# A change to a kernel

A Trainium2 kernel in raw Bass. Each change is traced through the code before it is run; then its result is given, and at the end why.

## The inputs

The reference program's inputs, by name, type and shape:

~~~text
x: float32 [2, 1024, 256]
ctx_1024: float32 [2, 77, 256]
L0_attn_ln_w: float32 [256]
L0_attn_ln_b: float32 [256]
L0_attn_in_proj_w: float32 [1160, 256]
L0_attn_conv_w: float32 [640, 1, 4]
L0_attn_conv_b: float32 [640]
L0_attn_dt_bias: float32 [8]
L0_attn_A_log: float32 [8]
L0_attn_D_skip: float32 [8]
L0_attn_norm_w: float32 [512]
L0_attn_out_proj_w: float32 [256, 512]
L0_ffn_gate_w: float32 [64, 256]
L0_ffn_gate_b: float32 [64]
L0_ffn_w1: float32 [64, 176, 256]
L0_ffn_w2: float32 [64, 256, 176]
L0_ffn_w3: float32 [64, 176, 256]
L0_ffn_ws1: float32 [352, 256]
L0_ffn_ws2: float32 [256, 352]
L0_ffn_ws3: float32 [352, 256]
~~~

## The kernel

This version passes the check below. Parts that the changes do not touch are left out, as marked.

~~~python
from contextlib import ExitStack
import numpy as np
import concourse.bass as bass
from concourse import mybir
F32 = mybir.dt.float32
I32 = mybir.dt.int32
U32 = mybir.dt.uint32
BF16 = mybir.dt.bfloat16
ALU = mybir.AluOpType
ACT = mybir.ActivationFunctionType
AX = mybir.AxisListType
P = 128
TOKENS, D = 2048, 256
SEQ = 1024
KD = D // P
TILES = 4
GROUP = TILES * P
GROUPS = TOKENS // GROUP
INNER, STATE, HEADS, HEAD = 512, 64, 8, 64
CONV_DIM, TAPS = INNER + 2 * STATE, 4
CB = CONV_DIM // P
PROJ = 2 * INNER + 2 * STATE + HEADS
CTX = 77
EXPERTS, TOP, CAP, FF = 64, 6, 128, 176
# ... lines 25 to 27 left out
RING, BUF = 8, 4
FIRST, DEEP = TOP, 6
# ... lines 30 to 32 left out
LAST = GROUPS - 1
# ... lines 34 to 39 left out
C_ID, C_LE, C_LT, C_ONE, C_IOTA, C_TOK, C_CARRY, C_PART, C_KEY = 0, 128, 256, 384, 512, 576, 592, 596, 600
C_ALL = C_KEY + EXPERTS
KEY = 2 * EXPERTS * CAP
def constants():
    c = np.zeros((P, C_ALL), np.float32)
    i = np.arange(P)
# ... lines 46 to 49 left out
    c[:, C_IOTA:C_IOTA + EXPERTS] = np.arange(EXPERTS)[None, :]
    c[:, C_TOK:C_TOK + TOKENS // P] = i[:, None] + P * np.arange(TOKENS // P)[None, :]
    c[:, C_CARRY:C_CARRY + GROUPS] = (np.arange(GROUPS) * GROUP % SEQ != 0)[None, :]
# ... lines 53 to 62 stand in the diff
    def of(self, g, k=None):
        return (g * self.per + (self.per if k is None else k)) * self.unit
# ... lines 65 to 76 stand in the diff
    TH = TILES * HEADS
    FILLS = 2 * TILES + 2 * TILES + 1
    LIST = FIRST + EXPERTS + RING
    FULL_GROUPS = 2
    SAFE = FULL_GROUPS * GROUP
    with ExitStack() as ctx:
        def sb(name, shape, dt=F32):
            return ctx.enter_context(nc.sbuf_tensor(name, shape, dt))
        def signal(name, per, unit=1, ahead=0):
            return Signal(nc, ctx, name, per, unit, ahead)
        bank = [ctx.enter_context(nc.psum_tensor(f"bank{i}", [P, 512], F32)) for i in range(8)]
        A, B, C, DD = bank[0:2], bank[2:4], bank[4:6], bank[6:8]
        cs = sb("cs", [P, C_ALL])
        ident, le, lt, ones = (cs[:, c:c + P] for c in (C_ID, C_LE, C_LT, C_ONE))
# ... lines 91 to 97 stand in the diff
        conv_b_s = sb("conv_b_s", [P, CB])
        rows8_s = sb("rows8_s", [P, 2, HEADS])
        neg_a = sb("neg_a", [P, HEADS])
        skip_w_s = sb("skip_w_s", [P, INNER // P])
        skip_diag = sb("skip_diag", [P, INNER // P, P])
        norm_w_s = sb("norm_w_s", [P, INNER // P])
        w_out_s = sb("w_out_s", [P, INNER // P, D])
        gate_s = sb("gate_s", [P, KD, EXPERTS])
# ... lines 106 to 124 left out
        dt_v, dt_abs, dt_u, dt_den, dt_s, dt_q, dt_p, dt_relu = (
            sb(f"dt_{n}", [P, TH]) for n in ("v", "abs", "u", "den", "s", "q", "p", "relu"))
        dt = sb("dt", [P, TILES, HEADS])
        a_s = sb("a_s", [P, TILES, HEADS])
# ... lines 129 to 131 left out
        cum = sb("cum", [P, TILES, HEADS])
        to_end = sb("to_end", [P, TILES, HEADS])
# ... lines 134 to 142 stand in the diff
        state = sb("state", [2 * STATE, TILES + 1, WIDE])
        y_off = sb("y_off", [P, TILES, INNER])
# ... lines 145 to 148 left out
        x1 = sb("x1", [P, TILES, D])
# ... lines 150 to 165 left out
        counts = sb("counts", [P, TILES + 1, EXPERTS], BF16)
# ... lines 167 to 172 left out
        e_num = sb("e_num", [EXPERTS, 6])
        e_hot = sb("e_hot", [EXPERTS, EXPERTS])
        f_hot = sb("f_hot", [EXPERTS, FIRST])
        e_blank = sb("e_blank", [1, RING])
        e_list_i = sb("e_list_i", [1, LIST + 1], I32)
# ... lines 178 to 195 left out
        yo = over(zs, 0, [P, RING, D])
        def up_weights(q, k, n):
            lo = k * W_UP + n * P
            return w_ring[q][:, lo:lo + (P if n < 2 else W_UP - 2 * P)]
# ... lines 200 to 206 stand in the diff
        s_second = signal("s_second", TILES, 16)
        s_zero = signal("s_zero", 4)
# ... lines 209 to 238 left out
        s_xs = signal("s_xs", TILES)
        s_btok = signal("s_btok", 1)
# ... lines 241 to 253 stand in the diff
        m_y = signal("m_y", TILES)
        m_off = signal("m_off", 2 * TILES)
# ... lines 256 to 287 left out
        s_elg = signal("s_elg", TILES)
# ... lines 289 to 295 left out
        m_rank = signal("m_rank", TILES)
        s_fits = signal("s_fits", 2 * TILES)
# ... lines 298 to 308 left out
        m_cnt = signal("m_cnt", 3)
        s_elist = signal("s_elist", 5)
# ... lines 311 to 330 left out
        def per_head(ap):
            return ap.rearrange("p (h c) -> p h c", h=HEADS)
        def half_heads(ap):
            return ap.rearrange("p (h c) -> p h c", h=HALF)
        def half_bank(banks, t):
            return banks[t // 2][:, t % 2 * D:(t % 2 + 1) * D]
        def score(t):
            return C[t // 2][:, t % 2 * P:t % 2 * P + CTX]
# ... lines 339 to 345 stand in the diff
            for g in range(LAST):
                scan(g)
                tail_and_front(g, g + 1)
            finale(LAST)
        def turned(g, t):
            return (DD if g == LAST and t < 2 else B)[t % 2]
# ... lines 352 to 355 left out
        def pair_end(t):
            return t // 2 * 2 + 2
# ... lines 358 to 364 left out
            def of(self, sig, back=0):
                n = self.j + 1 - back
                return n * sig.per * sig.unit if self.turn is None else (self.turn * RING + n) * (sig.per * sig.unit)
# ... lines 368 to 397 left out
        def _(sp):
# ... lines 399 to 404 left out
            load_x(0)
            sp.dma_start(cs[:], cst).then_inc(s_const.sem, 16)
# ... lines 407 to 413 stand in the diff
            sp.dma_start(ws3_s[:], ws3).then_inc(s_shared.sem, 16)
            for n, (lo, hi) in enumerate(SB):
                sp.dma_start(ws2_s[0:hi - lo, n, :], ws2[lo:hi, :]).then_inc(s_shared.sem, 16)
            def fill_rows(lo, hi):
                sp.dma_start(rows_dram[lo * CAP:hi * CAP].rearrange("(n p) w -> p n w", p=P),
                             blank[:].unsqueeze(1).to_broadcast([P, hi - lo, ROW])).then_inc(s_table.sem, 16)
            def fill_sum(lo, hi):
                sp.dma_start(acc[lo * P:hi * P].rearrange("(n p) d -> p n d", p=P),
                             blank[:, 0:D].unsqueeze(1).to_broadcast([P, hi - lo, D])).then_inc(s_second.sem, 16)
            def move_c(g):
                sp.wait_ge(s_conv.sem, s_conv.of(g))
                if g:
                    sp.wait_ge(m_g.sem, m_g.of(g - 1))
# ... lines 427 to 432 stand in the diff
            def scan(g):
# ... lines 434 to 437 left out
                sp.dma_start(ctx_s[:], ctx_in[g]).then_inc(ctx_loaded.sem, 16)
                sp.dma_start(ctx_t_s[:], ctx_t[g]).then_inc(ctx_loaded.sem, 16)
                if g:
# ... lines 441 to 454 stand in the diff
                if g == 0:
# ... lines 456 to 462 left out
                if g == 1:
# ... lines 464 to 470 stand in the diff
            def entry(at):
# ... lines 472 to 479 left out
            sp.wait_ge(m_y.sem, m_y.of(LAST))
            for q in range(FIRST):
                load_expert(q, full[q])
            sp.wait_ge(t_yg.sem, t_yg.of(LAST))
            sp.wait_ge(s_sumsq.sem, s_sumsq.of(LAST))
# ... lines 485 to 488 left out
            sp.wait_ge(s_elist.sem, s_elist.of(0))
# ... lines 490 to 531 left out
        def _(pool):
# ... lines 533 to 623 left out
            def add_early(step):
                rows, index, b = yo[:, step.slot(), :], tab_s[:, step.slot(), :], step.odd()
# ... lines 626 to 673 left out
            def add_rows(step):
                rows, index, b = yo[:, step.slot(-1), :], tab_s[:, step.slot(-1), :], step.odd(-1)
# ... lines 676 to 697 left out
        def _(act):
            act.wait_ge(s_early.sem, s_early.of(0))
            act.activation(neg_a[:], rows8_s[:, 1, :], ACT.Exp).then_inc(s_exp_a.sem, 1)
            def channels(g):
                for t in range(TILES):
# ... lines 703 to 705 left out
                    for k in range(KD):
                        ins = act.activation(xnt[:, k, t * P:(t + 1) * P], DD[t % 2][:, k * P:(k + 1) * P],
# ... lines 708 to 730 left out
            def token_major(g):
                for t in range(TILES):
# ... lines 733 to 735 left out
                    act.activation(xs[:, t, :], DD[t % 2][:], ACT.Copy).then_inc(s_xs.sem, 1)
# ... lines 737 to 739 left out
                act.activation(b_tok[:].rearrange("p t n -> p (t n)"), C[0][:, 0:TILES * STATE], ACT.Copy).then_inc(s_btok.sem, 1)
# ... lines 741 to 751 left out
            def scan(g):
# ... lines 753 to 756 left out
                for half in range(2):
                    side = slice(half * STATE, (half + 1) * STATE)
# ... lines 759 to 769 stand in the diff
                        act.wait_ge(s_drop.sem, s_drop.of(g, 2 * t + half + 1))
                        pair = m_s[:, t, half * (HEADS // 2):(half + 1) * (HEADS // 2), :]
                        act.activation(pair, pair, ACT.Exp, scale=-1.0).then_inc(s_decay.sem, 1)
# ... lines 773 to 784 left out
            def rows_to_score(g, tiles=ALL):
                for t in tiles:
# ... lines 787 to 789 left out
                    act.activation(xl_t[:, t % 2].rearrange("p k c -> p (k c)"), turned(g, t)[:, 0:D], ACT.Copy).then_inc(s_xlt.sem, 1)
# ... lines 791 to 900 left out
        def _(dve):
# ... lines 902 to 961 left out
            def dt_after(g):
                dve.wait_ge(s_u.sem, s_u.of(g))
                dve.tensor_scalar(dt_den[:], dt_u[:], 2.0, None, ALU.add).then_inc(s_sq.sem, 1)
                dve.wait_ge(s_sq.sem, s_sq.of(g, 1))
                dve.reciprocal(dt_den[:], dt_den[:]).then_inc(s_sq.sem, 1)
                dve.wait_ge(s_sq.sem, s_sq.of(g, 2))
                dve.tensor_tensor(dt_s[:], dt_u[:], dt_den[:], ALU.mult).then_inc(s_sq.sem, 1)
                dve.wait_ge(s_sq.sem, s_sq.of(g, 3))
                dve.tensor_tensor(dt_q[:], dt_s[:], dt_s[:], ALU.mult).then_inc(s_sq.sem, 1)
                dve.wait_ge(s_sq.sem, s_sq.of(g))
                dve.tensor_scalar(dt_p[:], dt_q[:], ATANH[0], None, ALU.mult).then_inc(s_poly.sem, 1)
                for n, c in enumerate(ATANH[1:]):
                    dve.wait_ge(s_poly.sem, s_poly.of(g, n + 1))
                    dve.scalar_tensor_tensor(out=dt_p[:], in0=dt_p[:], scalar=c, in1=dt_q[:],
                                             op0=ALU.add, op1=ALU.mult).then_inc(s_poly.sem, 1)
                dve.wait_ge(s_poly.sem, s_poly.of(g, len(ATANH)))
                dve.scalar_tensor_tensor(out=dt_p[:], in0=dt_p[:], scalar=1.0, in1=dt_s[:],
                                         op0=ALU.add, op1=ALU.mult).then_inc(s_poly.sem, 1)
                dve.wait_ge(s_poly.sem, s_poly.of(g))
                dve.wait_ge(s_dtv.sem, s_dtv.of(g))
                dve.scalar_tensor_tensor(out=dt[:].rearrange(flat), in0=dt_p[:], scalar=2.0,
                                         in1=dt_relu[:], op0=ALU.mult, op1=ALU.add).then_inc(s_dt.sem, 1)
                dve.wait_ge(s_dt.sem, s_dt.of(g, 1))
                if g == 0:
                    dve.wait_ge(s_wout.sem, s_wout.of(0))
                dve.tensor_tensor(a_s[:], dt[:], neg_a[:].unsqueeze(1).to_broadcast([P, TILES, HEADS]),
                                  ALU.mult).then_inc(s_dt.sem, 1)
# ... lines 989 to 995 left out
            def front(g):
# ... lines 997 to 1001 left out
                dve.wait_ge(s_weights.sem, s_weights.of(0))
# ... lines 1003 to 1007 left out
                for c in range(INNER // P):
                    dve.tensor_scalar(skip_diag[:, c, :], ident, skip_w_s[:, c:c + 1], None, ALU.mult).then_inc(s_diag.sem, 1)
                dve.tensor_copy(lt_b[:], lt).then_inc(s_small.sem, 1)
                dve.tensor_copy(ones_b[:], ones).then_inc(s_small.sem, 1)
# ... lines 1012 to 1014 left out
                first_apply(1)
# ... lines 1016 to 1043 stand in the diff
                if g * GROUP % SEQ == 0:
                    dve.memset(state[:, 0, :], 0.0).then_inc(s_state.sem, 1)
# ... lines 1046 to 1048 left out
                dve.tensor_tensor(gm[:], C[0][:].rearrange("p (t l) -> p t l", t=TILES),
                                  le.unsqueeze(1).to_broadcast([P, TILES, P]), ALU.mult).then_inc(s_gm.sem, 1)
                dve.wait_ge(s_gm.sem, s_gm.of(g))
                inputs(g)
            def masked_decay(g, t):
                dve.wait_ge(s_decay.sem, s_decay.of(g, 2 * t + 2))
                dve.tensor_tensor(m_s[:, t], m_s[:, t],
                                  gm[:, t, :].unsqueeze(1).to_broadcast([P, HEADS, P]), ALU.mult).then_inc(s_m.sem, 1)
            def next_state(g, t):
                dve.wait_ge(m_state.sem, m_state.of(g, 2 * t + 2))
                dve.wait_ge(s_sdec.sem, s_sdec.of(g, t + 1))
                dve.tensor_tensor(state[:, t + 1, :], C[1][:, 0:WIDE], state[:, t + 1, :], ALU.add).then_inc(s_state.sem, 1)
# ... lines 1061 to 1140 left out
            def choose(g, tiles=ALL):
# ... lines 1142 to 1164 left out
                if tiles[0] == 0:
                    if g:
                        dve.wait_ge(s_counts.sem, s_counts.of(g - 1))
                    dve.tensor_copy(counts[:, 0, :], counts[:, TILES, :]).then_inc(s_counts.sem, 1)
                for t in tiles:
                    dve.wait_ge(s_chosen.sem, s_chosen.of(g, t + 1))
                    dve.wait_ge(s_counts.sem, s_counts.of(g, t + 1))
                    dve.tensor_tensor(counts[:, t + 1, :], counts[:, t, :], chosen[:, t, :], ALU.add).then_inc(s_counts.sem, 1)
            def shared_mult(g, n):
                lo, hi = SB[n]
                dve.wait_ge(m_s3.sem, m_s3.of(g, n + 1))
                dve.wait_ge(s_hs.sem, s_hs.of(g, n + 1))
                dve.tensor_tensor(hs[0:hi - lo, n, :], shared_banks(g, n)[1][0:hi - lo, :], hs[0:hi - lo, n, :],
# ... lines 1178 to 1185 stand in the diff
                                             in1=cs[:, C_KEY:C_KEY + EXPERTS], op0=ALU.mult, op1=ALU.add).then_inc(s_fits.sem, 1)
                for t in tiles:
                    dve.wait_ge(s_fits.sem, s_fits.of(g, 2 * t + 2))
# ... lines 1189 to 1192 left out
                for t in tiles:
                    dve.wait_ge(s_order.sem, s_order.of(g, t + 1))
                    dve.tensor_scalar(slot_i[:, g % 2, t, :], top_key[:, t, :], -1.0, float(KEY), ALU.mult, ALU.add).then_inc(s_slot.sem, 1)
            def layer_out(g, tiles):
                for t in tiles:
# ... lines 1198 to 1201 left out
                    dve.tensor_tensor(o_s[:, t, :], half_bank(C, t % 2), x2[:, t, :], ALU.add).then_inc(s_o.sem, 1)
            active, e_rank = e_num[:, 1:2], e_num[:, 2:3]
            is_full, f_rank, is_early = e_num[:, 3:4], e_num[:, 4:5], e_num[:, 5:6]
            def full_flags():
                dve.wait_ge(m_full.sem, m_full.of(0, 1))
                dve.tensor_scalar(is_full, C[1][0:EXPERTS, 0:1], float(CAP), None, ALU.is_ge).then_inc(s_full.sem, 1)
            def full_order():
                dve.wait_ge(m_full.sem, m_full.of(0, 2))
                dve.tensor_copy(f_rank, C[1][0:EXPERTS, 1:2]).then_inc(s_full.sem, 1)
                dve.wait_ge(s_full.sem, s_full.of(0, 2))
                dve.tensor_scalar(is_early, f_rank, float(FIRST), is_full, ALU.is_lt, ALU.mult).then_inc(s_full.sem, 1)
                dve.tensor_scalar(f_hot[:], cs[0:EXPERTS, C_IOTA:C_IOTA + FIRST], f_rank, is_full,
                                  ALU.is_equal, ALU.mult).then_inc(s_full.sem, 1)
            def full_list():
                dve.wait_ge(m_full.sem, m_full.of(0, 3))
                dve.tensor_scalar(e_list_i[:, 0:FIRST], C[1][0:1, 0:FIRST], float(EXPERTS), None, ALU.add).then_inc(s_full.sem, 1)
            def first_counts():
                dve.wait_ge(m_cnt.sem, m_cnt.of(0, 1))
                dve.wait_ge(s_full.sem, s_full.of(0, 3))
                dve.tensor_scalar(active, C[0][0:EXPERTS, 0:1], 1.0, is_early, ALU.min, ALU.subtract).then_inc(s_elist.sem, 1)
            def active_order():
                dve.wait_ge(m_cnt.sem, m_cnt.of(0, 2))
                dve.tensor_copy(e_rank, C[0][0:EXPERTS, 1:2]).then_inc(s_elist.sem, 1)
                dve.wait_ge(s_elist.sem, s_elist.of(0, 2))
                dve.tensor_scalar(e_hot[:], cs[0:EXPERTS, C_IOTA:C_IOTA + EXPERTS], e_rank, active,
                                  ALU.is_equal, ALU.mult).then_inc(s_elist.sem, 1)
            def active_list():
                dve.wait_ge(m_cnt.sem, m_cnt.of(0, 3))
                dve.tensor_scalar(e_list_i[:, FIRST:FIRST + EXPERTS], C[0][0:1, P:P + EXPERTS], float(EXPERTS), None,
                                  ALU.add).then_inc(s_elist.sem, 1)
                dve.tensor_scalar(e_list_i[:, LIST:], C[0][0:1, 2:3], float(FIRST), None,
                                  ALU.add).then_inc(s_elist.sem, 1)
            def tail_and_front(g, f):
                halo(f)
                conv_taps(f, 0)
                conv_taps(f, 1)
# ... lines 1238 to 1248 left out
                if g + 2 < GROUPS:
                    first_apply(g + 2)
                conv_taps(f, 3)
# ... lines 1252 to 1263 stand in the diff
                dve.wait_ge(xb_in[q].sem, step.round(xb_in[q]))
                dve.tensor_copy(weight[:, q:q + 1], xb[q][:, bass.ds(e + D, 1)]).then_inc(s_wt.sem, 1)
# ... lines 1266 to 1355 left out
            dve.wait_ge(s_elist.sem, s_elist.of(0))
# ... lines 1357 to 1359 left out
        def _(pe):
            def blocks(src, dst, n):
                for k in range(n):
                    ins = pe.transpose(dst[:, k * P:(k + 1) * P], src[:, k * P:(k + 1) * P], ident)
                return ins
            def turn_in(g):
                if g == 0:
                    pe.wait_ge(s_const.sem, s_const.of(0))
# ... lines 1368 to 1374 stand in the diff
            def project_z(g, tiles=range(TILES)):
                if g == 0:
                    pe.wait_ge(s_weights.sem, s_weights.of(0))
                for t in tiles:
# ... lines 1379 to 1384 left out
                    for k in range(KD):
                        ins = pe.matmul(DD[t % 2][:], xnt[:, k, t * P:(t + 1) * P], w_in_s[:, k, 0:INNER],
                                        start=(k == 0), stop=(k == KD - 1))
                    ins.then_inc(m_z.sem, 1)
            def project_x(g, c):
# ... lines 1390 to 1395 left out
                for k in range(KD):
                    ins = pe.matmul(DD[c % 2][:], w_in_s[:, k, INNER + c * P:INNER + (c + 1) * P],
                                    xnt[:, k, :], start=(k == 0), stop=(k == KD - 1))
                ins.then_inc(m_x.sem, 1)
            def project_dt(g):
                pe.wait_ge(s_raw.sem, s_raw.of(g, CB - 1))
                for t in range(TILES):
                    for k in range(KD):
                        ins = pe.matmul(DD[1][:, t * HEADS:(t + 1) * HEADS], xnt[:, k, t * P:(t + 1) * P],
                                        w_in_s[:, k, PROJ - HEADS:], start=(k == 0), stop=(k == KD - 1))
                ins.then_inc(m_dt.sem, 1)
            def token_major(g):
                pe.wait_ge(s_z.sem, s_z.of(g))
                for t in range(TILES):
                    if t == 0:
                        pe.wait_ge(s_conv.sem, s_conv.of(g, CB - 1))
                    if t >= 2:
                        pe.wait_ge(s_xs.sem, s_xs.of(g, t - 1))
                    for c in range(INNER // P):
                        ins = pe.transpose(DD[t % 2][:, c * P:(c + 1) * P], conv[:, c, t * P:(t + 1) * P], ident)
                    ins.then_inc(t_x.sem, 1)
                pe.wait_ge(s_conv.sem, s_conv.of(g))
                if g:
                    pe.wait_ge(s_fits.sem, s_fits.of(g - 1))
                for t in range(TILES):
                    ins = pe.transpose(C[0][:, t * STATE:(t + 1) * STATE], conv[0:STATE, CB - 1, t * P:(t + 1) * P],
                                       ident[0:STATE, 0:STATE])
                ins.then_inc(t_b.sem, 1)
            def front(g):
                turn_in(g)
                for c in range(CB):
# ... lines 1427 to 1459 stand in the diff
                    pe.wait_ge(s_hs.sem, s_hs.of(g - 1))
                if t:
                    pe.wait_ge(s_yoff.sem, s_yoff.of(g, 2 * t))
                for half, c_rows in enumerate((c_t[:, t * P:(t + 1) * P], conv[STATE:P, CB - 1, t * P:(t + 1) * P])):
                    pe.matmul(half_bank(A[half:half + 1], t % 2), c_rows, state[half * STATE:(half + 1) * STATE, t, :],
                              start=True, stop=True).then_inc(m_off.sem, 1)
            def new_state(g, t):
# ... lines 1467 to 1471 left out
                for half in range(2):
                    pe.matmul(C[1][half * STATE:(half + 1) * STATE, 0:WIDE], b_tok[:, t, :],
                              xdec[:, t, half * WIDE:(half + 1) * WIDE], start=True, stop=True).then_inc(m_state.sem, 1)
# ... lines 1475 to 1484 left out
            def heads_out(g, t):
                pe.wait_ge(s_m.sem, s_m.of(g, t + 1))
                pe.wait_ge(s_xdt.sem, s_xdt.of(g, t + 1))
                for h in range(HEADS):
                    ins = pe.matmul(B[t % 2][:, h * HEAD:(h + 1) * HEAD], m_s[:, t, h, :],
# ... lines 1490 to 1504 stand in the diff
                    if t == TILES - 2:
                        turn_in(g + 1)
# ... lines 1507 to 1513 stand in the diff
            def project_out(g, t):
# ... lines 1515 to 1519 left out
                for k in range(INNER // P):
                    ins = pe.matmul(half_bank(A, t), yg_t[:, t % 2, k, :], w_out_s[:, k, :],
                                    start=(k == 0), stop=(k == INNER // P - 1))
                ins.then_inc(m_out.sem, 1)
# ... lines 1524 to 1534 left out
            def attention_score(g, t):
# ... lines 1536 to 1546 left out
                for k in range(KD):
                    ins = pe.matmul(score(t), xl_t[:, t % 2, k, :], ctx_t_s[:, k, :],
# ... lines 1549 to 1574 left out
            def logits(g, tiles=ALL):
                for t in tiles:
                    pe.wait_ge(s_xft.sem, s_xft.of(g, t + 1))
                    for k in range(KD):
                        ins = pe.matmul(logit(t), xf_t[:, k, t * P:(t + 1) * P], gate_s[:, k, :],
                                        start=(k == 0), stop=(k == KD - 1))
                    ins.then_inc(m_lg.sem, 1)
            def shared_in(g, n):
# ... lines 1583 to 1590 left out
                for k in range(KD):
                    ins = pe.matmul(into[0][0:hi - lo, :], ws1_s[:, k, lo:hi], xf_t[:, k, :],
                                    start=(k == 0), stop=(k == KD - 1))
                ins.then_inc(m_s1.sem, 1)
                if n >= back:
                    pe.wait_ge(s_hm.sem, s_hm.of(g, n + 1 - back))
                for k in range(KD):
                    ins = pe.matmul(into[1][0:hi - lo, :], ws3_s[:, k, lo:hi], xf_t[:, k, :],
                                    start=(k == 0), stop=(k == KD - 1))
                ins.then_inc(m_s3.sem, 1)
            def ranks(g, tiles=ALL):
                if g == 0:
                    pe.wait_ge(s_small.sem, s_small.of(0))
                for t in tiles:
                    pe.wait_ge(s_chosen.sem, s_chosen.of(g, t + 1))
# ... lines 1606 to 1611 stand in the diff
            def shared_out(g, tiles):
                if g:
                    pe.wait_ge(s_hm.sem, s_hm.of(g))
                if g:
                    pe.wait_ge(s_fits.sem, s_fits.of(g))
                pe.wait_ge(s_gm.sem, s_gm.of(min(g + 1, GROUPS - 1)))
                if tiles[0]:
                    pe.wait_ge(s_o.sem, s_o.of(g, tiles[0]))
                for t in tiles:
                    for n, (lo, hi) in enumerate(SB):
                        ins = pe.matmul(half_bank(C, t % 2), hs[0:hi - lo, n, t * P:(t + 1) * P],
                                        ws2_s[0:hi - lo, n, :], start=(n == 0), stop=(n == len(SB) - 1))
                    ins.then_inc(m_sh.sem, 1)
            def tail_and_front(g, f):
# ... lines 1626 to 1634 left out
                turn_xf(g)
# ... lines 1636 to 1645 stand in the diff
                if step.needs(back - ahead):
                    pe.wait_ge(s_xbt.sem, step.of(s_xbt, back - ahead))
                to = turned_rows(step, ahead)
                for k in range(KD):
                    ins = pe.transpose(to[:, k * P:(k + 1) * P], xb[q][:, k * P:(k + 1) * P], ident)
                ins.then_inc(t_xb.sem, 1)
            def up(step):
# ... lines 1653 to 1657 left out
                for n in range(3):
                    for k in range(KD):
                        w = up_weights(q, k, n)
                        ins = pe.matmul(B[b][0:w.shape[1], n * P:(n + 1) * P], w, xb_t[:, step.buf(), k, :],
                                        start=(k == 0), stop=(k == KD - 1))
                ins.then_inc(m_h.sem, 1)
# ... lines 1664 to 1679 left out
            def count_full():
                pe.matmul(C[1][0:EXPERTS, 0:1], counts[:, 0, :], ones_b[:, 0:1], start=True, stop=True).then_inc(m_full.sem, 1)
            def order_full():
                pe.wait_ge(s_full.sem, s_full.of(0, 1))
                pe.matmul(C[1][0:EXPERTS, 1:2], lt[0:EXPERTS, 0:EXPERTS], e_num[:, 3:4], start=True, stop=True).then_inc(m_full.sem, 1)
            def list_full():
                pe.wait_ge(s_full.sem, s_full.of(0, 4))
                pe.matmul(C[1][0:1, 0:FIRST], cs[0:EXPERTS, C_PART:C_PART + 1], f_hot[:], start=True, stop=True).then_inc(m_full.sem, 1)
            def count_all(g):
                pe.wait_ge(s_counts.sem, s_counts.of(g))
                pe.wait_ge(s_fits.sem, s_fits.of(g, TILES))
                pe.matmul(C[0][0:EXPERTS, 0:1], counts[:, TILES, :], ones_b[:, 0:1], start=True, stop=True).then_inc(m_cnt.sem, 1)
            def order_active():
                pe.wait_ge(s_elist.sem, s_elist.of(0, 1))
                pe.matmul(C[0][0:EXPERTS, 1:2], lt[0:EXPERTS, 0:EXPERTS], e_num[:, 1:2], start=True, stop=True).then_inc(m_cnt.sem, 1)
            def list_active():
                pe.wait_ge(s_elist.sem, s_elist.of(0, 3))
                pe.matmul(C[0][0:1, P:P + EXPERTS], cs[0:EXPERTS, C_PART:C_PART + 1], e_hot[:], start=True, stop=True)
                pe.matmul(C[0][0:1, 2:3], ones[0:EXPERTS, 0:1], e_num[:, 1:2], start=True, stop=True).then_inc(m_cnt.sem, 1)
# ... lines 1699 to 1713 stand in the diff
                inter(g, 3)
# ... lines 1715 to 1766 left out
                pe.wait_ge(s_elist.sem, s_elist.of(0))
# ... lines 1768 to 1775 left out
            pe.wait_ge(s_o.sem, s_o.of(LAST))
            pe.wait_ge(s_elist.sem, s_elist.of(0))
            n_active = number_of(pe, slice(LIST, LIST + 1), FIRST + EXPERTS, FIRST)
            steps(pe, n_active, step_matmuls)
# ... lines 1780 to 1786 stand in the diff
        return np.ascontiguousarray(np.asarray(a))
    def on_partitions(a):
        a = np.asarray(a)
        return lay(np.swapaxes(a.reshape((a.shape[0] // P, P) + a.shape[1:]), 0, 1))
    ctx_rows = np.asarray(ctx_1024)
    of_group = np.arange(GROUPS) * GROUP // SEQ
    w1, w3, w2 = (np.asarray(w).transpose(0, 2, 1) for w in (L0_ffn_w1, L0_ffn_w3, L0_ffn_w2))
    gap = np.zeros((EXPERTS, D, P // 2 - TAIL), w1.dtype)
    w_up = np.concatenate([w1[:, :, 0:P], w3[:, :, 0:P], w1[:, :, P:], gap, w3[:, :, P:]], axis=2)
    w_up = w_up.reshape(EXPERTS, KD, P, W_UP).transpose(0, 2, 1, 3).reshape(EXPERTS, P, KD * W_UP)
    def and_blank(a):
        return lay(np.concatenate([a, np.zeros_like(a[0:1])]))
# ... lines 1799 to 1805 stand in the diff
        "conv_b": on_partitions(L0_attn_conv_b),
        "rows8": lay(np.broadcast_to(np.stack([np.asarray(L0_attn_dt_bias), np.asarray(L0_attn_A_log)])[None],
                                     (P, 2, HEADS))),
        "skip_w": on_partitions(np.repeat(np.asarray(L0_attn_D_skip), HEAD)),
        "norm_w": on_partitions(L0_attn_norm_w),
        "w_out": on_partitions(np.asarray(L0_attn_out_proj_w).T),
        "ctx_in": lay(ctx_rows[of_group]),
# ... lines 1813 to 1828 left out
~~~

## The check

Each version is built for the chip and then run in the instruction-level simulator with its race detector on. The run must end, and the outputs must be finite and agree with the reference within bounds. A version can fail by a data race, a semaphore race, a deadlock, NaN or inf, wrong values, a read of memory that it has not written, or a refusal by the build. The simulator fills memory that was never written with NaN and refuses most reads of bytes that still belong to an earlier tile. The race detector takes semaphore waits and drains, with what follows from them, as order. Queue order serves between TensorE's matmuls and transposes, except in the row-tile case below; on another engine it does not order a compute instruction's write after an earlier compute instruction's read, whatever the distance. It also counts as data races, when nothing orders them, two engines on one PSUM bank and 32-partition quadrant, reads included; two matmuls from different row tiles of one tiling mode into one bank and quadrant; and two Pool instructions in which different Q7 cores both read or both write the same 16 partitions, the cores being counted from each operand's start partition. A wait on an engine's compute instruction covers its earlier compute instructions. Most reads of SBUF or PSUM bytes last written under another tensor's name are refused, padding included.

## Change 1, to the kernel above

~~~diff
--- before.py
+++ after.py
@@ -53,10 +53,6 @@
     c[:, C_PART] = i - EXPERTS
     c[:, C_KEY:C_KEY + EXPERTS] = KEY - CAP * np.arange(EXPERTS)[None, :]
     return c
-def row_pickers():
-    r = np.arange(3 * TILES * HEADS) % (TILES * HEADS)
-    pick = r[:, None] == np.arange(TILES * HEADS)[None, :]
-    return np.ascontiguousarray(np.broadcast_to(pick[:, :, None], (len(r), TILES * HEADS, P)))
 class Signal:
     def __init__(self, nc, ctx, name, per, unit=1, ahead=0):
         self.sem, self.per, self.unit, self.ahead = ctx.enter_context(nc.semaphore(name)), per, unit, ahead
@@ -65,12 +61,13 @@
     def turn(self, i, k=None):
         k = self.per if k is None else k
         return i * (self.per * self.unit) + (k + self.ahead) * self.unit
-def decoder_layer(nc, x, cst, picks, lnwb, w_in, conv_w, conv_b, rows8, skip_w, norm_w, w_out, ctx_in, ctx_t,
+def decoder_layer(nc, x, cst, lnwb, w_in, conv_w, conv_b, rows8, skip_w, norm_w, w_out, ctx_in, ctx_t,
                   gate_t, gate_b, w_main, w_tail, ws1, ws3, ws2, out):
     ROW = D + EXPERTS + 1
     TOK = ROW - 1
     rows_dram = nc.dram_tensor("expert_rows", ((EXPERTS + 1) * CAP, ROW), F32, kind="Internal").ap()
     acc = nc.dram_tensor("second_sum", (TOKENS, D), F32, kind="Internal").ap()
+    sums_dram = nc.dram_tensor("decay_sums", (GROUPS, TILES, HEADS, P), F32, kind="Internal").ap()
     rows_v = rows_dram.rearrange("(e c) w -> e c w", c=CAP)
     x_v = x.rearrange("(g t p) d -> g p t d", p=P, t=TILES)
     out_v = out.rearrange("(g t p) d -> g p t d", p=P, t=TILES)
@@ -91,7 +88,6 @@
         iota = cs[:, C_IOTA:C_IOTA + EXPERTS]
         lt_b = sb("lt_b", [P, P], BF16)
         ones_b = sb("ones_b", [P, P], BF16)
-        pick_s = sb("pick_s", [3 * TH, TH, P], BF16)
         lnwb_s = sb("lnwb_s", [P, 2, KD])
         w_in_s = sb("w_in_s", [P, KD, PROJ])
         conv_w_s = sb("conv_w_s", [P, CB, TAPS])
@@ -134,9 +130,7 @@
         e_cum = sb("e_cum", [P, TILES, HEADS])
         e_end = sb("e_end", [P, TILES, HEADS])
         e_tot = sb("e_tot", [P, TILES, HALF])
-        cum_parts = sb("cum_parts", [3 * TH, P], BF16)
-        cum_mid = sb("cum_mid", [TH, P], BF16)
-        cum_rest = sb("cum_rest", [TH, 2, P])
+        cum_row = sb("cum_row", [TH, P])
         xdec = sb("xdec", [P, TILES, INNER])
         gm = sb("gm", [P, TILES, P])
         m_s = sb("m_s", [P, TILES, HEADS, P])
@@ -200,7 +194,7 @@
         s_const = signal("s_const", 1, 16)
         s_early = signal("s_early", 4, 16)
         s_w_in = signal("s_w_in", 1, 16)
-        s_weights = signal("s_weights", 6, 16)
+        s_weights = signal("s_weights", 5, 16)
         s_shared = signal("s_shared", 5, 16)
         s_blank = signal("s_blank", 2)
         s_table = signal("s_table", FILLS, 16)
@@ -241,13 +235,14 @@
         s_xdt = signal("s_xdt", TILES)
         m_cum = signal("m_cum", 3)
         s_cum = signal("s_cum", 2)
-        s_parts = signal("s_parts", 6)
+        s_row = signal("s_row", 1)
+        row_out = signal("row_out", 1, 16)
+        rows_in_m = signal("rows_in_m", TILES, 16)
         s_ecum = signal("s_ecum", 4)
         s_diag = signal("s_diag", INNER // P)
         s_xdec = signal("s_xdec", TILES)
         m_g = signal("m_g", 1)
         s_gm = signal("s_gm", 1)
-        m_rows = signal("m_rows", 2 * TILES)
         s_drop = signal("s_drop", 2 * TILES)
         s_decay = signal("s_decay", 2 * TILES)
         s_m = signal("s_m", TILES)
@@ -339,7 +334,7 @@
         def logit(t):
             return C[t // 2][:, t % 2 * EXPERTS:(t % 2 + 1) * EXPERTS]
         def rank(t):
-            return C[t // 2][:, D + t % 2 * EXPERTS:D + (t % 2 + 1) * EXPERTS]
+            return C[0][:, D + t * EXPERTS:D + (t + 1) * EXPERTS]
         ALL, PAIRS = range(TILES), (range(0, 2), range(2, 4))
         def rounds(front, scan, tail_and_front, finale):
             front(0)
@@ -407,7 +402,7 @@
             for dst, src in ((lnwb_s, lnwb), (rows8_s, rows8), (conv_w_s, conv_w), (conv_b_s, conv_b)):
                 sp.dma_start(dst[:], src).then_inc(s_early.sem, 16)
             sp.dma_start(w_in_s[:], w_in).then_inc(s_w_in.sem, 16)
-            for dst, src in ((pick_s, picks), (skip_w_s, skip_w), (norm_w_s, norm_w), (w_out_s, w_out), (gate_s, gate_t),
+            for dst, src in ((skip_w_s, skip_w), (norm_w_s, norm_w), (w_out_s, w_out), (gate_s, gate_t),
                              (gate_b_s, gate_b)):
                 sp.dma_start(dst[:], src).then_inc(s_weights.sem, 16)
             sp.dma_start(ws1_s[:], ws1).then_inc(s_shared.sem, 16)
@@ -427,6 +422,15 @@
                 if g:
                     sp.wait_ge(m_off.sem, m_off.of(g - 1))
                 sp.dma_start(c_t[:], conv[STATE:P, CB - 1, :]).then_inc(c_moved.sem, 16)
+            def spread_rows(g, tiles):
+                if tiles[0] == 0:
+                    sp.wait_ge(s_row.sem, s_row.of(g))
+                    sp.dma_start(sums_dram[g].rearrange("t h l -> (t h) l"), cum_row[:]).then_inc(row_out.sem, 16)
+                    if g:
+                        sp.wait_ge(m_y.sem, m_y.of(g - 1))
+                    sp.wait_ge(row_out.sem, row_out.of(g))
+                for t in tiles:
+                    sp.dma_start(m_s[:, t], sums_dram[g, t].unsqueeze(0).to_broadcast([P, HEADS, P])).then_inc(rows_in_m.sem, 16)
             def store_out(g):
                 sp.wait_ge(s_o.sem, s_o.of(g))
                 sp.dma_start(out_v[g], o_s[:]).then_inc(o_out.sem, 16)
@@ -441,14 +445,16 @@
                     store_out(g - 1)
                 if g == 0:
                     for t in range(TILES):
-                        sp.wait_ge(m_rows.sem, m_rows.of(g, 2 * t + 2))
+                        sp.wait_ge(s_decay.sem, s_decay.of(g, 2 * t + 2))
                         fill_rows(8 * t, 8 * t + 4)
                         sp.wait_ge(m_y.sem, m_y.of(g, t + 1))
                         fill_rows(8 * t + 4, 8 * t + 8)
             def front(g):
                 load_x(1)
                 sp.wait_ge(s_blank.sem, s_blank.of(0))
+                spread_rows(g, range(0, 1))
                 move_c(g)
+                spread_rows(g, range(1, TILES))
             def tail_and_front(g, f):
                 if g + 2 < GROUPS:
                     load_x(g + 2)
@@ -464,7 +470,9 @@
                     for t in range(TILES):
                         sp.wait_ge(m_att.sem, m_att.of(g, t + 1))
                         fill_sum(4 * t, 4 * t + 4)
+                spread_rows(f, range(0, 1))
                 move_c(f)
+                spread_rows(f, range(1, TILES))
             def finale(g):
                 scan(g)
             rounds(front, scan, tail_and_front, finale)
@@ -759,11 +767,11 @@
                     total = C[1][side, TH:2 * TH].rearrange("p (t h) -> p t h", h=HEADS)
                     act.activation(e_tot[side], total[:, :, half * HALF:(half + 1) * HALF], ACT.Exp).then_inc(s_ecum.sem, 1)
                 for t in range(TILES):
+                    act.wait_ge(rows_in_m.sem, rows_in_m.of(g, t + 1))
                     for half in range(2):
-                        act.wait_ge(m_rows.sem, m_rows.of(g, 2 * t + half + 1))
                         for j in range(HEADS // 2):
                             h = half * (HEADS // 2) + j
-                            ins = act.activation(m_s[:, t, h, :], DD[half][:, j * P:(j + 1) * P], ACT.Relu,
+                            ins = act.activation(m_s[:, t, h, :], m_s[:, t, h, :], ACT.Relu,
                                                  scale=-1.0, bias=cum[:, t, h:h + 1])
                         ins.then_inc(s_drop.sem, 1)
                     for half in range(2):
@@ -1016,28 +1024,20 @@
                 dt_before(g)
                 conv_taps(g, 2)
                 conv_taps(g, 3)
+                dt_after(g)
                 conv_taps(g, 4)
-                dt_after(g)
                 scan_in(g)
             def scan_in(g):
                 dve.wait_ge(m_cum.sem, m_cum.of(g))
                 if g:
-                    dve.wait_ge(m_rows.sem, m_rows.of(g - 1))
-                rows = C[1][0:TH, 2 * TH:2 * TH + P]
-                dve.tensor_copy(cum_parts[0:TH, :], rows).then_inc(s_parts.sem, 1)
+                    dve.wait_ge(row_out.sem, row_out.of(g - 1))
+                dve.tensor_copy(cum_row[:], C[1][0:TH, 2 * TH:2 * TH + P]).then_inc(s_row.sem, 1)
+                if g:
+                    dve.wait_ge(s_drop.sem, s_drop.of(g - 1))
                 dve.tensor_copy(cum[:].rearrange(flat), C[1][:, 0:TH]).then_inc(s_cum.sem, 1)
-                dve.wait_ge(s_parts.sem, s_parts.of(g, 1))
-                dve.tensor_tensor(cum_rest[:, 0, :], rows, cum_parts[0:TH, :], ALU.subtract).then_inc(s_parts.sem, 1)
                 dve.wait_ge(s_cum.sem, s_cum.of(g, 1))
                 dve.tensor_tensor(to_end[:].rearrange(flat), C[1][:, TH:2 * TH], cum[:].rearrange(flat),
                                   ALU.subtract).then_inc(s_cum.sem, 1)
-                dve.wait_ge(s_parts.sem, s_parts.of(g, 2))
-                dve.tensor_copy(cum_mid[:], cum_rest[:, 0, :]).then_inc(s_parts.sem, 1)
-                dve.wait_ge(s_parts.sem, s_parts.of(g, 3))
-                dve.tensor_tensor(cum_rest[:, 1, :], cum_rest[:, 0, :], cum_mid[:], ALU.subtract).then_inc(s_parts.sem, 1)
-                dve.tensor_copy(cum_parts[TH:2 * TH, :], cum_mid[:]).then_inc(s_parts.sem, 1)
-                dve.wait_ge(s_parts.sem, s_parts.of(g, 4))
-                dve.tensor_copy(cum_parts[2 * TH:3 * TH, :], cum_rest[:, 1, :]).then_inc(s_parts.sem, 1)
             def scan_start(g):
                 if g:
                     dve.wait_ge(s_state.sem, s_state.of(g - 1))
@@ -1178,8 +1178,8 @@
                                   ALU.mult).then_inc(s_hm.sem, 1)
             def place(g, tiles=ALL):
                 for t in tiles:
-                    if t % 2 == 0:
-                        dve.wait_ge(m_rank.sem, m_rank.of(g, pair_end(t)))
+                    if t == tiles[0]:
+                        dve.wait_ge(m_rank.sem, m_rank.of(g, tiles[-1] + 1))
                     dve.scalar_tensor_tensor(out=fits[:, t, :], in0=rank(t), scalar=float(CAP),
                                              in1=chosen[:, t, :], op0=ALU.is_lt, op1=ALU.mult).then_inc(s_fits.sem, 1)
                     dve.scalar_tensor_tensor(out=key[:, t, :], in0=rank(t), scalar=-1.0,
@@ -1252,12 +1252,12 @@
                 choose_max(g)
                 dt_after(f)
                 choose(g)
+                scan_in(f)
                 shared_mult(g, 0)
                 conv_taps(f, 4)
                 shared_mult(g, 1)
                 place(g)
                 shared_mult(g, 2)
-                scan_in(f)
             def keep_weight(step, at):
                 e = number_of(dve, at, EXPERTS)
                 q = step.slot()
@@ -1368,7 +1368,7 @@
                 for t in range(TILES):
                     pe.wait_ge(s_xh.sem, s_xh.of(g, t + 1))
                     if g and t == 0:
-                        pe.wait_ge(s_drop.sem, s_drop.of(g - 1))
+                        pe.wait_ge(s_xs.sem, s_xs.of(g - 1))
                     if t >= 2:
                         pe.wait_ge(s_xnt.sem, s_xnt.of(g, t - 1))
                     blocks(xh[:, t, :], DD[t % 2], KD).then_inc(t_xh.sem, 1)
@@ -1427,33 +1427,24 @@
                     project_x(g, c)
                 project_dt(g)
                 project_z(g)
+                decay_sums(g)
                 token_major(g)
-                scan_in(g)
-            def scan_in(g):
+                b_times_c(g)
+            def decay_sums(g):
                 pe.wait_ge(s_dt.sem, s_dt.of(g))
+                if g:
+                    pe.wait_ge(s_elg.sem, s_elg.of(g - 1))
                 a_all = a_s[:].rearrange(flat)
                 pe.matmul(C[1][:, 0:TH], le, a_all, start=True, stop=True).then_inc(m_cum.sem, 1)
                 pe.matmul(C[1][:, TH:2 * TH], ones, a_all, start=True, stop=True).then_inc(m_cum.sem, 1)
                 pe.matmul(C[1][0:TH, 2 * TH:2 * TH + P], a_all, le, start=True, stop=True).then_inc(m_cum.sem, 1)
+            def b_times_c(g):
                 pe.wait_ge(c_moved.sem, c_moved.of(g))
                 pe.wait_ge(s_btok.sem, s_btok.of(g))
                 for t in range(TILES):
                     ins = pe.matmul(C[0][:, t * P:(t + 1) * P], conv[0:STATE, CB - 1, t * P:(t + 1) * P],
                                     c_t[:, t * P:(t + 1) * P], start=True, stop=True)
                 ins.then_inc(m_g.sem, 1)
-            def rows(g, t):
-                if t == 0:
-                    pe.wait_ge(s_parts.sem, s_parts.of(g))
-                for half in range(2):
-                    if t:
-                        pe.wait_ge(s_drop.sem, s_drop.of(g, 2 * t - 1 + half))
-                    elif half == 0:
-                        pe.wait_ge(s_xs.sem, s_xs.of(g))
-                    for j in range(HEADS // 2):
-                        h = t * HEADS + half * (HEADS // 2) + j
-                        ins = pe.matmul(DD[half][:, j * P:(j + 1) * P], pick_s[:, h, :], cum_parts[:],
-                                        start=True, stop=True)
-                    ins.then_inc(m_rows.sem, 1)
             def inter(g, t):
                 pe.wait_ge(s_state.sem, s_state.of(g, t + 1))
                 if g and t == 0:
@@ -1490,15 +1481,10 @@
                                     xdt[:, t, h * HEAD:(h + 1) * HEAD], start=False, stop=(h == HEADS - 1))
                 ins.then_inc(m_y.sem, 1)
             def scan(g):
-                rows(g, 0)
                 for t in range(TILES):
                     inter(g, t)
-                    if t == 0:
-                        rows(g, 1)
                     new_state(g, t)
                     skip(g, t)
-                    if t + 2 < TILES:
-                        rows(g, t + 2)
                     if t % 2 and g:
                         shared_out(g - 1, (t - 1, t))
                     heads_out(g, t)
@@ -1507,7 +1493,7 @@
             def turn_yg(g, t):
                 pe.wait_ge(s_yg.sem, s_yg.of(g, t + 1))
                 if g == LAST:
-                    pe.wait_ge(s_drop.sem, s_drop.of(g))
+                    pe.wait_ge(s_xs.sem, s_xs.of(g))
                 elif t < 2:
                     pe.wait_ge(s_ysum.sem, s_ysum.of(g, min(t + 3, TILES)))
                 blocks(yg[:, t, :], turned(g, t), INNER // P).then_inc(t_yg.sem, 1)
@@ -1606,6 +1592,8 @@
                     pe.wait_ge(s_counts.sem, s_counts.of(g, t + 1))
                     if t % 2 == 0:
                         pe.wait_ge(s_elg.sem, s_elg.of(g, pair_end(t)))
+                    if g == LAST and t == 2:
+                        pe.wait_ge(s_fits.sem, s_fits.of(g, 2 * t))
                     pe.matmul(rank(t), lt_b[:], chosen[:, t, :], start=True, stop=False)
                     pe.matmul(rank(t), ones_b[:], counts[:, t, :],
                               start=False, stop=True).then_inc(m_rank.sem, 1)
@@ -1636,10 +1624,11 @@
                 logits(g)
                 shared_in(g, 0)
                 shared_in(g, 1)
+                decay_sums(f)
                 ranks(g)
                 shared_in(g, 2)
                 token_major(f)
-                scan_in(f)
+                b_times_c(f)
             def rows_in(step, ahead):
                 q, back = step.slot(ahead), 1 if step.early(ahead) else 2
                 pe.wait_ge(xb_in[q].sem, step.round(xb_in[q], ahead))
@@ -1699,15 +1688,10 @@
             def finale(g):
                 early, late = PAIRS
                 step = [Step(None, j) for j in range(FIRST)]
-                rows(g, 0)
                 for t in (0, 1, 2):
                     inter(g, t)
-                    if t == 0:
-                        rows(g, 1)
                     new_state(g, t)
                     skip(g, t)
-                    if t + 2 < TILES:
-                        rows(g, t + 2)
                     if t == 1:
                         shared_out(g - 1, early)
                     heads_out(g, t)
@@ -1780,7 +1764,6 @@
 def kernel(x, ctx_1024, L0_attn_ln_w, L0_attn_ln_b, L0_attn_in_proj_w, L0_attn_conv_w, L0_attn_conv_b,
            L0_attn_dt_bias, L0_attn_A_log, L0_attn_D_skip, L0_attn_norm_w, L0_attn_out_proj_w, L0_ffn_gate_w,
            L0_ffn_gate_b, L0_ffn_w1, L0_ffn_w2, L0_ffn_w3, L0_ffn_ws1, L0_ffn_ws2, L0_ffn_ws3):
-    import ml_dtypes
     import concourse.bacc as _bacc
     from concourse.bass_utils import run_bass_kernel_spmd as _run
     def lay(a):
@@ -1799,7 +1782,6 @@
     arrays = {
         "x": lay(np.asarray(x).reshape(TOKENS, D)),
         "cst": constants(),
-        "picks": row_pickers().astype(ml_dtypes.bfloat16),
         "lnwb": lay(np.stack([on_partitions(L0_attn_ln_w), on_partitions(L0_attn_ln_b)], axis=1)),
         "w_in": on_partitions(np.asarray(L0_attn_in_proj_w).T),
         "conv_w": on_partitions(np.asarray(L0_attn_conv_w)[:, 0, :]),
~~~

### Trace

1. The hunks in order.
- `row_pickers`, input `picks` and `pick_s` go. DRAM `sums_dram` (GROUPS, 4, 8, 128) comes.
- `cum_parts`, `cum_mid`, `cum_rest` become `cum_row` [32, 128].
- `s_weights` goes from 6 to 5. `s_parts` and `m_rows` go. `s_row`, `row_out` (1×16) and `rows_in_m` (4×16) come.
- `rank(t)` moves wholly into `C[0]`.
- SP gains `spread_rows`, and its fill waits use `s_decay`.
- ACT applies Relu in place on `m_s` after `rows_in_m`, no longer from DD.
- DVE: `dt_after` is earlier in the front, `scan_in` is rewritten and moved, and `place` waits for its whole tile set.
- PE: `turn_in` and last-group `turn_yg` wait on `s_xs`. `scan_in` is split into `decay_sums` and `b_times_c`. `rows` goes, and `ranks` gains an `s_fits` wait.
- Host: the `picks` array goes.

2. Counts. The `s_weights` loop now has skip_w, norm_w, w_out, gate and gate_b, which is 5 DMAs and matches per=5. Semaphores grow by one net (two out, three in). SBUF use shrinks, since `pick_s` held 32·128·2 = 8192 bytes per partition.

3. Who writes `cum_row`? `dve.tensor_copy(cum_row[:], C[1][0:TH, 2*TH:2*TH+P])` covers all 32 partitions and 128 columns before `s_row`. The third `decay_sums` matmul writes columns 64 to 191 of `C[1]`, partitions 0 to 31, exactly those read. For g=1 the overwrite waits for `row_out.of(0)`, so the store of group 0 has read its source. Closed.

4. DRAM round trip. SP stores `sums_dram[g]`, then `sp.wait_ge(row_out.sem, row_out.of(g))`, value 16(g+1), before any load. The Trainium skill on DMAs says a dependent DMA must wait on the first one's completion semaphore, and that is done. Row index t·8+h agrees with `(t h) l`. The broadcast fills `m_s[:, t]` as [128, 8, 128]. Closed on both order and shape.

5. Can the loads overwrite `m_s` while PE still reads it for the previous group? At t=0 with g>0 SP waits `m_y.of(g-1)`, 4g increments, which follows all `heads_out` reads. Tiles 1 to 3 come later on the same issuing queue, after the same wait. Closed.

6. Completion of the loads, group 0. SP issues DMA t=0 with +16 on `rows_in_m`. `move_c` then waits on `s_conv` and issues another DMA. Then DMAs for t=1, 2, 3 go out back to back, each +16 on the same semaphore. Does anything wait on `rows_in_m` between them? `for t in tiles: sp.dma_start(...).then_inc(rows_in_m.sem, 16)` holds no wait, and nothing in `move_c` names it.

7. The consumer is `act.wait_ge(rows_in_m.sem, rows_in_m.of(g, t + 1))`. The values are 16, 32, 48, 64 for g=0 and 80, 96, 112, 128 for g=1. For g=0, t=1 the wait is 32. Once t=0 has given 16, the next 16 may be a mixture from t=1, 2 and 3. The skill's DMA page describes this case: two DMAs in flight sharing one semaphore let the earlier threshold pass before the earlier transfer has landed, and completion is not FIFO per issuing engine. Each load is split over SDMA engines that finish independently.

8. Could another wait give the missing order? ACT waits only on this semaphore before reading `m_s[:, t]` in this block. `s_cum` concerns the sums, and `row_out` is complete before the loads start. The t=0 wait at 16 is exposed too once t=1 is issued, since SP does not wait for t=0 to land. Only the value 64(g+1) needs every increment. The thresholds at t=0, 1, 2 can be met by different increments. This suspicion stays open as a failure.

9. Across groups. Group g+1's loads start after `m_y.of(g)`, which follows ACT's last wait of 64(g+1), so groups do not mix. The ambiguity lies inside each group.

10. `C[1]` sharing. `decay_sums(f)` overwrites columns 0 to 191 over logits of tiles 2 and 3, but it waits `s_elg.of(g)`. Ranks now lie in `C[0]` columns 256 to 511, so they do not meet DVE's `scan_in(f)` read of `C[1]`. For g<LAST `place` waits for all four ranks. For LAST, DVE reads pair 0 after `m_rank` 2, and PE holds tile 2 for `s_fits.of(g, 4)`, all four operations of tiles 0 and 1. No bank meeting there.

11. `cum` overwritten while ACT still uses it as bias? `dve.wait_ge(s_drop.sem, s_drop.of(g - 1))` stands directly before the copy. `to_end` waits `s_cum.of(g, 1)` for its read of `cum`. Closed.

12. DD. Its readers through `rows` are gone. `turn_in(g+1)` waits `s_xs.of(g)`, the last ACT read of `DD` in `token_major`, and the last group's `turn_yg` does likewise. Closed.

13. Deadlock. SP waits `s_row.of(f)` before `move_c(f)`; DVE's `scan_in(f)` precedes `conv_taps(f, 4)` and needs only `m_cum.of(f)`. PE's `decay_sums(f)` needs `s_dt.of(f)` and `s_elg.of(g)`, then `ranks` follows. PE's `shared_in(g, 1)` precedes `decay_sums(f)`, and DVE's `shared_mult(g, 0)` now follows `scan_in(f)`. A cycle needs `back` to be 1 there, and the line setting `back` is left out. No cycle is shown by the printed lines.

14. Operands. ACT Relu reads and writes the same fp32 elements of SBUF `m_s` with a [P,1] bias, which is legal. Values: Relu(cum − row sum) is the old formula, now with the full fp32 row.

15. Weighing. The handshakes for `cum_row`, DRAM, `C[1]`, `cum` and DD close. The partial waits on `rows_in_m`, with up to four loads in flight on one counter, do not, and they occur from group 0 on. The same gap also leaves ACT's read of `m_s` unordered with the load, but its nature is a threshold that different increments can meet. The forecast is a semaphore race report, with a data race as the lesser alternative.

Verdict before the run: it fails with a semaphore race (chance of passing: 10 in 100).

### Result

The version failed with a semaphore race.

~~~text
SemaphoreRace: Activation (I-1979) waits for semaphore $146 rows_in_m >= 16, which can be met by SP (I-76) (incremented it to 16) and also by SP (I-81) (incremented it to 64): on hardware the wait may pass after either.
~~~

## Trying a fix

Steps 6 to 8 found it. SP's I-76 and I-81 are two of group 0's four loads; ACT's I-1979 is the tile 0 wait for 16, which I-81's increment can also meet. A repair must give tile 0 its own count and let the others be awaited only in full.

~~~diff
--- before.py
+++ after.py
@@ -238,5 +238,6 @@
         s_row = signal("s_row", 1)
         row_out = signal("row_out", 1, 16)
-        rows_in_m = signal("rows_in_m", TILES, 16)
+        row0_in_m = signal("row0_in_m", 1, 16)
+        rows_in_m = signal("rows_in_m", TILES - 1, 16)
         s_ecum = signal("s_ecum", 4)
         s_diag = signal("s_diag", INNER // P)
@@ -431,5 +432,6 @@
                     sp.wait_ge(row_out.sem, row_out.of(g))
                 for t in tiles:
-                    sp.dma_start(m_s[:, t], sums_dram[g, t].unsqueeze(0).to_broadcast([P, HEADS, P])).then_inc(rows_in_m.sem, 16)
+                    landed = rows_in_m if t else row0_in_m
+                    sp.dma_start(m_s[:, t], sums_dram[g, t].unsqueeze(0).to_broadcast([P, HEADS, P])).then_inc(landed.sem, 16)
             def store_out(g):
                 sp.wait_ge(s_o.sem, s_o.of(g))
@@ -768,5 +770,7 @@
                     act.activation(e_tot[side], total[:, :, half * HALF:(half + 1) * HALF], ACT.Exp).then_inc(s_ecum.sem, 1)
                 for t in range(TILES):
-                    act.wait_ge(rows_in_m.sem, rows_in_m.of(g, t + 1))
+                    if t < 2:
+                        landed = rows_in_m if t else row0_in_m
+                        act.wait_ge(landed.sem, landed.of(g))
                     for half in range(2):
                         for j in range(HEADS // 2):
~~~

Tile 0 is awaited at 16(g+1), the other three together at 48(g+1), so every counted increment is needed; the next group's follow `m_y.of(g)`. One semaphore is added. A hidden second fault is possible: the last group's late ranks now lie in `C[0]`, where `count_all` writes after only `s_fits.of(g, TILES)`, so `place` may meet it. Left-out waits decide that, which tempers the odds. Chance of passing: 66 in 100.

The patched version failed with a data race.

~~~text
PsumBankConflict: PSUM bank conflict (core 0): DVE READ(bank4) and the earlier PE WRITE(bank4) both use PSUM bank 4, partitions 0-31, and nothing orders them: the earlier instruction is PE instruction #914 and engine DVE is only synchronized with PE instructions through #913. Two engines may not access one 2048-byte PSUM bank within the same 32-partition quadrant at the same time, reads included and whether or not their bytes overlap (here partitions 0-63 on PE and 0-127 on DVE): the bank is one single-ported RAM per partition and the hardware does not arbitrate. On trn2 the NEFF runs to completion and NRT reports TRAINIUM_NC_ERROR_TYPE_PSUM_COLLISION (NRT_EXEC_COMPLETED_WITH_ERR, code 1004), a colliding read can return corrupted data and a colliding Activation or DVE write is mostly dropped; measured for every pairing of a PE write, an Activation read or write and a DVE read or write in one block, clean across quadrants and across banks. Order the two with a semaphore wait, or put them on different banks. (neuron-cc's scheduler fences such pairs, in a pass concourse does not run; Ti
~~~

### A second try, on top of the first

The semaphore race is gone; a second fault that it hid now shows, the one the first forecast feared. The message, cut at its end, names bank 4, `C[0]`: PE's #914 writes partitions 0-63, DVE reads 0-127 knowing PE only through #913. That fits `count_all`, which writes `C[0][0:EXPERTS, 0:1]`, likely straight after the late `ranks`. It waits for `s_fits.of(g, TILES)`, four of eight increments, tiles 0 and 1 only. This sufficed while tiles 2 and 3 ranked in `C[1]`; the changed `rank(t)` puts them in `C[0]`, where `place` reads them meanwhile. `count_all` must wait for all eight. The wait belongs there, since its write is the offender; `order_active` and `list_active` follow it on PE, and `shared_out` already waits so.

~~~diff
--- before.py
+++ after.py
@@ -1681,5 +1681,5 @@
             def count_all(g):
                 pe.wait_ge(s_counts.sem, s_counts.of(g))
-                pe.wait_ge(s_fits.sem, s_fits.of(g, TILES))
+                pe.wait_ge(s_fits.sem, s_fits.of(g))
                 pe.matmul(C[0][0:EXPERTS, 0:1], counts[:, TILES, :], ones_b[:, 0:1], start=True, stop=True).then_inc(m_cnt.sem, 1)
             def order_active():
~~~

`s_fits.of(g)` comes after both reads of `rank(t)` for every tile, so no `place` read remains when `count_all` writes. The risk is a deadlock if DVE reached `first_counts` before the late `place`, or PE reached `count_all` before the late `ranks`. The message speaks against both: the read knew #913 but not #914, so it likely precedes the wait on `m_cnt`. Another hidden fault in `C[0]` remains possible. Chance of passing: 84 in 100.

The patched version passed the check.

The run confirms the two patches together, neither alone; nothing ran on a chip. They cure both faults. Given up is ACT's start on tile 1 before tiles 2 and 3 land. "A repair must give tile 0 its own count" is too strict: one counter awaited at 64(g+1), or one per load, serves. "after only `s_fits.of(g, TILES)`" omits `s_counts.of(g)`. That `count_all` follows the late ranks directly was guessed at left-out lines.

## Why change 1 failed

The rule for the loads is the detector's, and the Trainium skill's page "DMA: Bandwidth & Descriptors" gives its ground: a load runs on up to 16 engines that finish independently, so later loads can fill an earlier threshold. Before the change `m_rows` counted PE matmuls, which complete in order.

The second rule is that PE and DVE may not use one PSUM bank and quadrant unordered. The old `rank(t)` kept tiles 2 and 3 out of `count_all`'s bank.

A chip could be harmed: Relu could read parts of `m_s[:, t]` that have not landed. The skill page reports stale partitions measured in that pattern.

The trace in hindsight. Steps 6 to 8 decided the first fault.

Step 13 is false in one clause: it says that `scan_in(f)` needs only `m_cum.of(f)`, but for f>0 the printed lines also wait for `row_out.of(f - 1)` and `s_drop.of(f - 1)`, as steps 3 and 11 note. Both waits name the group before.

Step 10 ends with "No bank meeting there", which the first try's run contradicts. It follows `ranks` and `place`, but not `count_all`, whose wait for 4 of 8 `s_fits` increments covers tiles 0 and 1 only, while `rank(2)` and `rank(3)` now lie in `C[0]` too. The semaphore race had hidden this.

Step 13 leaves a cycle open on the unseen `back`. The patched version ended its run, so no deadlock arose there.

To carry over. When a consumer takes several DMA loads one by one, check that each load in flight has its own semaphore, that the consumer waits for the full count of those sharing one, or that the issuer sends the next only after the one before has landed or the consumer's wait has passed; a partial threshold on a counter shared by loads in flight names no load. When a PSUM tile moves to another bank, check every other writer and reader of that bank, those outside the diff included.
